# A change to a kernel

A Trainium2 kernel in raw Bass. Each change is traced through the code before it is run; then its result is given, and at the end why.

## The inputs

From the reference program:

~~~python
kernel_name = 'mk_xattn_ffn_d4_seqx_r8_913e8e'
~~~

The reference program's inputs, by name, type and shape:

~~~text
x: float32 [8, 256, 128]
ctx_1024: float32 [8, 64, 128]
L0_xattn_Wq: float32 [128, 128]
L0_xattn_Wkv: float32 [128, 16]
L0_xattn_Wo: float32 [128, 128]
L0_ffn_norm_g: float32 [128]
L0_ffn_norm_b: float32 [128]
L0_ffn_slot_g: float32 [128]
L0_ffn_slot_b: float32 [128]
L0_ffn_scale: float32 [1]
L0_ffn_slot_embeds: float32 [16, 64, 128]
L0_ffn_Wg: float32 [16, 128, 256]
L0_ffn_bg: float32 [16, 256]
L0_ffn_Wu: float32 [16, 128, 256]
L0_ffn_bu: float32 [16, 256]
L0_ffn_Wd: float32 [16, 256, 128]
L0_ffn_bd: float32 [16, 128]
L1_xattn_w_sim: float32 [384]
L1_xattn_b_sim: float32 [1]
L1_xattn_W_qv: float32 [512, 128]
L1_xattn_b_qv: float32 [128]
L1_ffn_gate_w: float32 [64, 128]
L1_ffn_gate_bias: float32 [64]
L1_ffn_Wg: float32 [64, 88, 128]
L1_ffn_Wu: float32 [64, 88, 128]
L1_ffn_Wd: float32 [64, 128, 88]
L1_ffn_Sg: float32 [176, 128]
L1_ffn_Su: float32 [176, 128]
L1_ffn_Sd: float32 [128, 176]
L2_xattn_Wq_w: float32 [128, 128]
L2_xattn_Wq_b: float32 [128]
L2_xattn_Wk_w: float32 [128, 128]
L2_xattn_Wk_b: float32 [128]
L2_xattn_Wv_w: float32 [128, 128]
L2_xattn_Wv_b: float32 [128]
L2_ffn_router_w: float32 [8, 128]
L2_ffn_w1: float32 [128, 1536]
L2_ffn_w2: float32 [1536, 128]
L3_xattn_Wk: float32 [128, 128]
L3_xattn_Wv: float32 [128, 128]
L3_xattn_bv: float32 [128]
L3_xattn_Wq: float32 [128, 128]
L3_xattn_bq: float32 [128]
L3_xattn_Wo: float32 [128, 128]
L3_xattn_bo: float32 [128]
L3_ffn_w1: float32 [512, 128]
L3_ffn_conv_w: float32 [512, 1, 3]
L3_ffn_conv_b: float32 [512]
L3_ffn_w2: float32 [128, 512]
~~~

## The kernel

This version passes the check below. Parts that the changes do not touch are left out, as marked.

~~~python
from contextlib import ExitStack
import concourse.bass as bass
from concourse import mybir
ALU = mybir.AluOpType
ACT = mybir.ActivationFunctionType
AX = mybir.AxisListType
F32 = mybir.dt.float32
BF16 = mybir.dt.bfloat16
F32R = mybir.dt.float32r
P = 128
B, N, D = 8, 256, 128
C = 64
T = B * N
# ... lines 14 to 40 left out
def build_program(nc, A, out):
    with ExitStack() as ctx:
# ... lines 43 to 92 left out
        xall = xw[:, 0:2 * T].rearrange("p (h t) -> p h t", h=2)
# ... lines 94 to 148 left out
        slotsT = carve(E0, B, S0)
# ... lines 150 to 276 left out
        xh_hi = sem("xh_hi")
        xh_lo = sem("xh_lo")
# ... lines 279 to 322 left out
        slots_sb = sem("slots_sb")
        eg_ready = sem("eg_ready")
        eu_ready = sem("eu_ready")
# ... lines 326 to 408 left out
        def later(step, k):
            return not isinstance(step, int) or step >= k
# ... lines 411 to 418 left out
        def norm_half(q, half):
            return xall[:, half, 512 * q:512 * q + 512]
# ... lines 421 to 424 left out
        def logit_part(b, c0, n):
            return PT[:, c0:c0 + n, bass.ds(b * N, N)]
        def shift_row(b):
            return xn[:, bass.ds(b * TB, TB), :].rearrange("p a n -> p (a n)")
# ... lines 429 to 459 left out
        def _(sp):
# ... lines 461 to 482 left out
            def load_egu(e, k, free):
                sp.wait_ge(wgu_lo, free)
                sp.dma_start(egu[:, k, :], A["egu"][bass.ds(e, 1), :, :].rearrange("a p n -> (a p) n")).then_inc(egu_in[k], 16)
            def load_edn(e, k, free):
                sp.wait_ge(ed_ready, free)
                sp.dma_start(edn[:, k, :], A["edn"][bass.ds(e, 1), :, :].rearrange("a p n -> (a p) n")).then_inc(edn_in[k], 16)
# ... lines 489 to 502 left out
            def load_gu(c, k, free):
                sp.wait_ge(wgu_lo, free + STEPS0)
                sp.dma_start(w1gu(k), A["w1"][bass.ds(c, 1), :, 0:2 * P].rearrange("a p n -> (a p) n")).then_inc(egu_in[k], 16)
            def load_dn(c, k, free):
                sp.wait_ge(wdn_lo, free)
                sp.dma_start(w1dn(k), A["w1"][bass.ds(c, 1), :, 2 * P:3 * P].rearrange("a p n -> (a p) n")).then_inc(edn_in[k], 16)
# ... lines 509 to 531 left out
        def _(pool):
# ... lines 533 to 560 left out
            def ln_power(L, g):
                s = slice(4 * g, 4 * g + 4)
                pool.wait_ge(ln_var, NG * L + g + 1)
                if applied_by_act(L, g):
                    pool.tensor_tensor(stats[:, s, 0], wide(zero[:, :], 4), mv[:, s, 0], ALU.subtract)
# ... lines 566 to 572 left out
                if applied_behind(L, g):
# ... lines 574 to 578 left out
                    then(pool.tensor_tensor(xn[:, s, :], X[:, s, :], wide(mv[:, s, 0:1], 4, D), ALU.subtract))
                    pool.tensor_tensor(xn[:, s, :], xn[:, s, :], wide(rstd[:, s].unsqueeze(2), 4, D), ALU.mult).then_inc(ln_xn, 1)
            def gate_up0_low(n, k, f):
                pool.wait_ge(wgu_hi, n + 1)
                pool.tensor_tensor(wgu_pair(f, 1), egu_part(k, f), wgu_pair(f, 0).bitcast(F32), ALU.subtract).then_inc(wgu_lo, 1)
            def experts0_low():
                gate_up0_low(0, 0, 0)
                def shifted(b, j):
# ... lines 587 to 589 left out
                    pool.tensor_tensor(part, part, wide(shift_row(b).unsqueeze(1), 2, N), ALU.subtract).then_inc(pt_shifted, 1)
                def expert_pair(i, last=False):
                    for k in range(2):
                        for f in range(2):
# ... lines 594 to 596 left out
                            if later(i, 1):
# ... lines 598 to 605 left out
            def gate_up1_low(c, slot):
                pool.wait_ge(wgu_hi, c + 1 + STEPS0)
                pool.tensor_tensor(wgu[:, slot, 1, :], w1gu(slot), wgu[:, slot, 0, :].bitcast(F32), ALU.subtract).then_inc(wgu_lo, 1)
            def down1_low(c, slot):
                pool.wait_ge(wdn_hi, c + 1)
                pool.tensor_tensor(wdn[:, slot, 1, :], w1dn(slot), wdn[:, slot, 0, :].bitcast(F32), ALU.subtract).then_inc(wdn_lo, 1)
            def hidden1_low(n, s):
                pool.wait_ge(hh_hi, n + 1)
                pool.tensor_tensor(hh[:, s % 4, 1, :], h1[:, s % 2, :], hh[:, s % 4, 0, :].bitcast(F32), ALU.subtract).then_inc(hh_lo, 1)
            def experts1_low():
# ... lines 616 to 620 left out
                for q in range(NG):
                    r = slice(4 * q, 4 * q + 4)
                    pool.wait_ge(rw_done, q + 1)
                    pool.tensor_copy(rw[:, r, 1, :], rw[:, r, 0, :]).then_inc(rw_twice, 1)
                for g in range(NG):
                    pool.wait_ge(sd_sb, g + 1)
                    r = slice(4 * g, 4 * g + 4)
                    pool.tensor_tensor(X[:, r, :], X[:, r, :], oT[:, 512 * g:512 * g + 512].rearrange("p (t d) -> p t d", t=4), ALU.add)
                def chunk_group(j, last=False):
                    for s in range(4 * RG):
# ... lines 631 to 634 left out
                        if later(j, 1) or s:
# ... lines 636 to 643 left out
            def hidden2_low(n):
                pool.wait_ge(hh_hi, DONE1 + n + 1)
                pool.tensor_tensor(hh[:, n % 4, 1, :], h2[:, n % 2, :], hh[:, n % 4, 0, :].bitcast(F32), ALU.subtract).then_inc(hh_lo, 1)
            def w2_low(part):
                c = slice(NC2 // 2 * part, NC2 // 2 * (part + 1))
                pool.wait_ge(wgu_hi, STEPS0 + NC1 + 1 + part)
                pool.tensor_tensor(w2r[:, 1, c], w2all[:, c], w2r[:, 0, c].bitcast(F32), ALU.subtract).then_inc(wgu_lo, 1)
# ... lines 651 to 653 left out
            def quantised_norm():
                def scaled(g):
                    s = slice(4 * g, 4 * g + 4)
                    pool.wait_ge(qi_done, 2 * g + 1)
                    pool.tensor_tensor(qa[:, s, :], xn[:, s, :], wide(qs3[:, s].unsqueeze(2), 4, D), ALU.mult).then_inc(ln_rstd, 1)
                for g in range(NG):
                    s = slice(4 * g, 4 * g + 4)
# ... lines 661 to 663 left out
                    then(pool.tensor_tensor(xn[:, s, :], X[:, s, :], wide(mv[:, s, 0:1], 4, D), ALU.subtract))
                    pool.tensor_tensor(xn[:, s, :], xn[:, s, :], wide(rstd[:, s].unsqueeze(2), 4, D), ALU.mult).then_inc(ln_xn, 1)
                    scaled(g)
            for L in range(LAYERS):
# ... lines 668 to 675 left out
                if L == 0:
# ... lines 677 to 698 left out
                    then(pool.tensor_tensor(slot_n, slot_raw, wide(srstd[:, 2, :].unsqueeze(2), ES // P, D), ALU.subtract))
# ... lines 700 to 708 left out
                if L == 1:
# ... lines 710 to 716 left out
                    pool.wait_ge(xh_lo, E0)
# ... lines 718 to 741 left out
                if L == 5:
                    pool.wait_ge(ln_xn, NG * 5 + NG)
                    for g in range(NG):
                        r = slice(512 * g, 512 * g + 512)
                        pool.wait_ge(xh_hi, E0 + NG + g + 1)
                        pool.tensor_tensor(norm_half(g, 1), xnT[:, r], norm_half(g, 0).bitcast(F32), ALU.subtract).then_inc(xh_lo, 1)
                    pool.wait_ge(rw_done, NG + 1)
                    w2_low(1)
                    experts2_low()
                if L == 6:
                    for k in range(3):
                        pool.wait_ge(w3_hi, k + 1)
                        pool.tensor_tensor(hh[:, k, 1, :], w3f[:, k, :], hh[:, k, 0, :].bitcast(F32), ALU.subtract).then_inc(w3_lo, 1)
        @block.scalar
        def _(act):
            def copy(dst, src):
                return act.activation(dst, src, ACT.Copy)
            def load_table(func):
                act.activation(unused[:, :], epst[:, 0:1], func)
            def ln_evac_group(L, g):
                act.wait_ge(ln_tp, NG * L + g + 1)
                dst = xnT[:, 512 * g:512 * g + 512]
                if L == 1:
                    ins = act.activation(dst, bank(LN_BANKS[1][g]), ACT.Identity, scale=cols[:, COL["norm_g"]:COL["norm_g"] + 1],
                                         bias=cols[:, COL["norm_b"]:COL["norm_b"] + 1])
                else:
                    ins = copy(dst, bank(ln_bank(L, g)))
                ins.then_inc(ln_xnT, 1)
            def ln_evac(L):
                for g in range(NG):
                    ln_evac_group(L, g)
            act.wait_ge(kv_mm, 1)
            copy(krep, bank(5)).then_inc(krep_done, 1)
            def token_rows(g):
                act.wait_ge(ln_tp, g + 1)
                copy(xnT[:, 512 * g:512 * g + 512], bank(4)).then_inc(ln_xnT, 1)
            def queries(g):
                act.wait_ge(q_mm, g + 1)
                act.activation(qT[:, 512 * g:512 * g + 512], bank(4), ACT.Copy, scale=float(HD) ** -0.5).then_inc(q_sb, 1)
            def weight_rows(u):
                act.wait_ge(et_ready, u + 1)
                if u >= 2:
                    act.wait_ge(av_ready, u - 1)
                copy(simET[:, u % 2, :], psum[:, 4:6, :].rearrange("p a n -> p (a n)")).then_inc(et_sb, 1)
            token_rows(0)
            queries(0)
            for t in range(NT + 3):
                g = (t + 2) // 4
                if t == 1:
                    act.wait_ge(kv_mm, 2)
                    act.wait_ge(consts, 2)
                    vps = psum[:, 6, 256:256 + B * HD].rearrange("p (b d) -> p b d", b=B)
                    for par in range(2):
                        for r in range(2):
                            at = 16 * par + HD * r
                            last = copy(vstrip[C * r:C * r + C, :, par, at:at + HD], vps[C * r:C * r + C])
                    last.then_inc(vstrip_done, 1)
                if t % 4 == 2 and t < NT - 2:
                    token_rows(g)
                    queries(g)
                if 1 <= t <= NT:
                    weight_rows(t - 1)
                if t < NT:
                    act.wait_ge(sim_used, t + 1)
                    if t >= 2:
                        act.wait_ge(et_ready, t - 1)
                    act.activation(simE[:, t % 2, :], simS[:, t % 2].rearrange("p h k -> p (h k)"), ACT.Exp).then_inc(exp_done, 1)
                if t == NT:
                    act.wait_ge(se_n, 2)
                    for g in range(2):
                        act.wait_ge(se_tp, g + 1)
                        act.activation(seT[:, 512 * g:512 * g + 512], bank(g), ACT.Identity, scale=slot_gs[:, 0:1], bias=slot_gs[:, 1:2])\
                            .then_inc(se_T, 1)
                    for g in range(2):
                        ln_evac_group(1, g)
            def bexp(k):
                act.wait_ge(bmax_done, k + 1)
                if k >= 4:
                    act.wait_ge(bT_ready, k - 3)
                for c in range(2):
                    last = act.activation(qb[:, k % 4, c, :], logit_part(k // 4, 2 * (k % 4) + c, 1).rearrange("p a n -> p (a n)"), ACT.Exp, scale=-1.0,
                                          bias=nmB[:, k % 4, c:c + 1], accum_out=sumB[:, k % 4, c:c + 1])
                last.then_inc(bexp_done, 1)
            def gate_up0_high(n, i, k, f):
                act.wait_ge(egu_in[k], i * 16 + 16)
# ... lines 827 to 832 stand in the diff
                               scale=cols[:, COL["norm_g"]:COL["norm_g"] + 1], bias=cols[:, COL["norm_b"]:COL["norm_b"] + 1])\
                    .then_inc(slots_sb, 1)
            bexp(0)
            bexp(1)
            bexp(2)
            for q in range(4 * B + 2):
                if q + 3 < 4 * B:
                    bexp(q + 3)
                if q in (4, 14):
                    ln_evac_group(1, 2 if q == 4 else NG - 1)
                if q == 4 * B - 4:
                    gate_up0_high(0, 0, 0, 0)
                if q == 4 * B - 2:
                    load_table(ACT.Gelu)
                if q >= 4 and q % 4 == 1:
# ... lines 848 to 853 stand in the diff
                    act.wait_ge(h0_done, n - 1)
                act.activation(gel[:, f, :], bank(f), ACT.Gelu, bias=ebias[:, bass.ds(e, 1), f:f + 1].rearrange("p a b -> p (a b)"))\
                    .then_inc(gelu_done, 1)
            def eo_evac(e, k, pairs_out=None):
                act.wait_ge(ed_ready, e * 2 + 2)
                if pairs_out is not None:
                    act.wait_ge(eoT_tp[1], pairs_out)
                act.activation(eoT[:, :, k, :], bank(4 + k).rearrange("p (b s) -> p b s", s=S0), ACT.Identity,
                               bias=ebias[:, bass.ds(e, 1), 4:5].rearrange("p a b -> p (a b)")).then_inc(eo_sb, 1)
            def row_evac(b):
                act.wait_ge(least_mm, b * 2 + 2)
                copy(shift_row(b), psum[:, 7, N:2 * N]).then_inc(row_sb, 1)
            def combine_exp(t):
                act.wait_ge(pt_shifted, 4 * (t // TB) + 4)
                part = PT[:, :, P * t:P * t + P]
                act.activation(part, part, ACT.Exp, scale=-1.0).then_inc(pt_sb, 1)
            def eo_low(c):
                act.wait_ge(eoT_tp[0], c + 1)
                copy(eo[:, bass.ds(c, 1), 0:4, 0:D].rearrange("p a b o -> p (a b) o"), bank(6).rearrange("p (b o) -> p b o", o=D)).then_inc(eo_tok[0], 1)
            def expert_pair(i, last=False):
                for k in range(2):
                    for f in range(2):
                        n = i * 4 + (2 * k + f)
                        if f == 0:
                            gate_up0_high(n + 1, i, k, 1)
                        elif k == 0:
                            gate_up0_high(n + 1, i, 1, 0)
# ... lines 881 to 886 stand in the diff
                            eo_low(i - 2)
                row_evac(i)
            expert_pair(0)
            expert_pair(1)
            with act.Fori(2, E0 // 2 - 1) as i:
                expert_pair(i)
            expert_pair(E0 // 2 - 1, True)
            load_table(ACT.Exp)
            eo_evac(E0 - 2, 0, E0 // 2 - 1)
            eo_evac(E0 - 1, 1)
            combine_exp(0)
            eo_low(E0 // 2 - 2)
            eo_low(E0 // 2 - 1)
            for t in range(1, NT):
                combine_exp(t)
            def sim_rows(q):
                act.wait_ge(simT_mm, q + 2)
                act.activation(simT[:, q, :], psum[:, q % 2, 0:N], ACT.Identity, bias=dw2T[:, q:q + 1]).then_inc(simT_sb, 1)
            ln_evac_group(2, 0)
            act.wait_ge(simT_mm, 1)
            act.activation(dw2T, psum[:, 0, 0:B // 2], ACT.Identity, bias=scal[:, 1:2]).then_inc(simT_sb, 1)
            act.wait_ge(simT_sb, 1)
            sim_rows(0)
            ln_evac_group(2, 1)
            sim_rows(1)
            ln_evac_group(2, 2)
            sim_rows(2)
            ln_evac_group(2, 3)
            sim_rows(3)
            for hf in range(2):
                act.wait_ge(sim_sub, hf + 1)
                act.activation(e1[:, 8 * hf:8 * hf + 8, :], s1[:, 8 * hf:8 * hf + 8, :], ACT.Exp).then_inc(sim_exp, 1)
            act.wait_ge(bt_max, 1)
            act.activation(bt[0:B, :], psum[0:B, 7, 0:N], ACT.Exp, bias=bsm[0:B, 0:1], accum_out=bsm[0:B, 1:2]).then_inc(bt_exp, 1)
            for hf in range(2):
                act.wait_ge(aT_tp, hf + 1)
                copy(aT[:, 2 * hf:2 * hf + 2, :], bank(4 + hf).rearrange("p (q n) -> p q n", q=2)).then_inc(aT_sb, 1)
            act.wait_ge(bt_tp, 2)
            copy(btT, psum[:, 7, 256:256 + TB * B]).then_inc(btT_sb, 1)
            for g in range(NG):
                act.wait_ge(hq_mm, g + 1)
                copy(hq_part(hqT, g), bank(HQ_BANKS[g]).rearrange("p (q n) -> p q n", q=2)).then_inc(hq_sb, 1)
            act.wait_ge(hc_mm, 1)
            copy(hcT, psum[:, 7, 288:288 + B]).then_inc(hc_sb, 1)
            for g in range(NG):
                r = slice(512 * g, 512 * g + 512)
                act.wait_ge(ln_tp, NG * 3 + g + 1)
                copy(xnT[:, r], bank(LN_BANKS[3][g])).then_inc(ln_xnT, 1)
                copy(norm_half(g, 0), bank(LN_BANKS[3][g])).then_inc(xh_hi, 1)
            act.wait_ge(x_done, 3 * NT)
            for hf in range(2):
                act.wait_ge(rl_mm, hf + 1)
                act.activation(sc1[:, 8 * hf:8 * hf + 8, :], bank(hf).rearrange("p (t e) -> p t e", e=E1), ACT.Sigmoid).then_inc(rl_sig, 1)
            def gate_up1_high(c, slot, loaded):
                act.wait_ge(egu_in[slot], loaded)
                if later(c, 2):
                    act.wait_ge(up_ready, c * NG - NG)
                copy(wgu[:, slot, 0, :], w1gu(slot)).then_inc(wgu_hi, 1)
            def down1_high(c, slot, loaded):
                act.wait_ge(edn_in[slot], loaded)
                if later(c, 2):
                    act.wait_ge(down_done, c * NG - NG)
                copy(wdn[:, slot, 0, :], w1dn(slot)).then_inc(wdn_hi, 1)
            def silu1(n, k):
                act.wait_ge(gate_ready, n + 1)
                if later(n, 2):
                    act.wait_ge(prod_done, n - 1)
                act.activation(sil[:, k, :], bank(k), ACT.Silu).then_inc(nl_done, 1)
            def hidden1_high(n, s):
                act.wait_ge(hid_done, n + 1)
                if later(n, 4):
                    act.wait_ge(down_done, n - 3)
                copy(hh[:, s % 4, 0, :], h1[:, s % 2, :]).then_inc(hh_hi, 1)
            gate_up1_high(0, 0, 8 * E0 + 16)
            down1_high(0, 0, 8 * E0 + 16)
            act.wait_ge(pool_made, 2)
            copy(selr[:, :, :], sel1)
            for m in range(2 * NG):
                act.wait_ge(sg_ready, m + 1)
                act.activation(silS[0:I1, m, :], psum[0:I1, 3 + m % 2, :], ACT.Silu)
                copy(uS[0:I1, m, :], psum[0:I1, 5 + m % 2, :]).then_inc(sil_s, 1)
            for g in range(NG):
                act.wait_ge(sd_ready, g + 1)
                copy(oT[:, 512 * g:512 * g + 512], bank(SD_BANKS[g])).then_inc(sd_sb, 1)
            silu1(0, 0)
            silu1(1, 1)
            for q in range(NG):
                act.wait_ge(rw_tp, q + 1)
                copy(rwr[:, 512 * q:512 * q + 512], bank(4 + q)).then_inc(rwr_hi, 1)
            for k in range(2 * RG):
                act.wait_ge(rb_mm, 2 * k + 1)
                copy(rwb[:, k // 2, 1024 * (k % 2):1024 * (k % 2) + 512], bank(4 + 2 * (k % 2))).then_inc(rb_sb[0], 1)
            def chunk_group1(j, last=False):
                for s in range(4 * RG):
                    if later(j, 1) or s >= 2:
# ... lines 982 to 984 left out
                    if later(j, 1) or s:
# ... lines 986 to 994 left out
            for q in range(NG):
# ... lines 996 to 998 left out
                copy(oT[:, 512 * q:512 * q + 512], bank(4 + q)).then_inc(o1_done, 1)
# ... lines 1000 to 1009 left out
            def pairs_evac(n, hf):
                act.wait_ge(e2_tp, 2 * n + hf + 1)
                copy(e2T[:, 512 * hf:512 * hf + 512], bank(PAIRS_T[n] + hf)).then_inc(e2_sb, 1)
            def values_evac(to, hf, count, k):
                act.wait_ge(v2_mm, count)
                copy(to[:, B // 2 * hf:B // 2 * (hf + 1), :].rearrange("p b d -> p (b d)"), bank(k)).then_inc(v2_sb, 1)
            def w2_high(part):
                c = slice(NC2 // 4 * part, NC2 // 4 * (part + 1))
                return copy(w2r[:, 0, c], w2all[:, c])
# ... lines 1019 to 1025 left out
            copy(kq2, bank(6)).then_inc(qk2_sb, 1)
# ... lines 1027 to 1045 left out
            copy(k3T, bank(6)).then_inc(qk2_sb, 1)
# ... lines 1047 to 1050 left out
            copy(kq3, bank(4)).then_inc(qk2_sb, 1)
            def tokens5(g):
                r = slice(512 * g, 512 * g + 512)
                act.wait_ge(ln_tp, NG * 5 + g + 1)
                copy(xnT[:, r], bank(LN_BANKS[5][g])).then_inc(ln_xnT, 1)
            def tokens5_high(g):
                copy(norm_half(g, 0), bank(LN_BANKS[5][g])).then_inc(xh_hi, 1)
# ... lines 1058 to 1073 left out
            def hidden2_high(n):
# ... lines 1075 to 1077 left out
                copy(hh[:, n % 4, 0, :], h2[:, n % 2, :]).then_inc(hh_hi, 1)
            def row2(k):
                act.wait_ge(rb_mm, NG * RG + k + 1)
                copy(cB[:, k // NG, 512 * (k % NG):512 * (k % NG) + 512], bank(4 + k % NG)).then_inc(rb_sb[0], 1)
            act.wait_ge(rw_tp, NG + 2)
            copy(cT[0:3 * E2, 1024:2048], bank(7).bitcast(BF16)[0:3 * E2, :]).then_inc(rw_sb[1], 1)
# ... lines 1084 to 1090 left out
            for q in range(NG):
# ... lines 1092 to 1094 left out
                copy(o2T[:, 512 * q:512 * q + 512], bank(4 + q)).then_inc(o2_sb, 1)
            def weights3_high(k):
                copy(hh[:, k, 0, :], w3f[:, k, :]).then_inc(w3_hi, 1)
# ... lines 1098 to 1111 left out
            copy(cbias, conv_bias).then_inc(w3_hi, 1)
# ... lines 1113 to 1120 left out
            def token_high(g):
                act.wait_ge(xq_tp, g + 1)
                copy(padded(0, g), bank(2 + g % 2).rearrange("p (b n) -> p b n", b=2)).then_inc(xq_hi, 1)
# ... lines 1124 to 1137 left out
            def integers_in(u):
                q, ks = STEPS3[u]
                c = slice(NC3 * ks[0], NC3 * (ks[-1] + 1))
# ... lines 1141 to 1143 left out
                copy(giT[:, q % 2, c].rearrange("p c n -> p (c n)"), step_bank(u).bitcast(BF16)[:, P * c.start:P * c.stop]).then_inc(gi_sb, 1)
# ... lines 1145 to 1184 left out
        def _(dve):
# ... lines 1186 to 1190 left out
            def ln_stats(L, g):
# ... lines 1192 to 1205 left out
                s = slice(4 * g, 4 * g + 4)
# ... lines 1207 to 1210 left out
            def ln_apply(L, g):
# ... lines 1212 to 1214 left out
                for t in range(4 * g, 4 * g + 4):
                    last = dve.tensor_scalar(xn[:, t, :], X[:, t, :], mv[:, t, 0:1], rstd[:, t:t + 1], ALU.subtract, ALU.mult)
# ... lines 1217 to 1227 left out
            def norm_low(L, g):
                dve.wait_ge(xh_hi, E0 + NG * (L // 2 - 1) + g + 1)
                dve.tensor_tensor(norm_half(g, 1), bank(LN_BANKS[L][g]), norm_half(g, 0).bitcast(F32), ALU.subtract).then_inc(xh_lo, 1)
            def output_groups(L, base):
                for g in range(NG):
                    r = slice(4 * g, 4 * g + 4)
# ... lines 1234 to 1236 left out
                    if g >= 1 and not applied_behind(L, g - 1) and not applied_by_act(L, g - 1):
                        ln_apply(L, g - 1)
            def token_scales(g):
                r = slice(4 * g, 4 * g + 4)
                dve.wait_ge(ln_xn, NG * 7 + g + 1)
                then(dve.tensor_reduce(am3[:, r], xn[:, r, :], AX.X, ALU.max, apply_absolute_value=True))
                then(dve.tensor_scalar(rs3[:, r], am3[:, r], 1.0 / 127.0, 1e-5 / 127.0, ALU.mult, ALU.max))
                dve.reciprocal(qs3[:, r], rs3[:, r]).then_inc(qi_done, 1)
            def token_integers(g):
                r = slice(4 * g, 4 * g + 4)
                dve.wait_ge(ln_rstd, NG * 7 + g + 1)
                then(dve.tensor_scalar(qa[:, r, :], qa[:, r, :], MAGIC, MAGIC + 127.0, ALU.add, ALU.min))
                dve.tensor_scalar(qa[:, r, :], qa[:, r, :], MAGIC - 128.0, MAGIC, ALU.max, ALU.subtract).then_inc(qi_done, 1)
            def token_low(g):
                dve.wait_ge(xq_hi, g + 1)
                dve.tensor_tensor(padded(1, g), bank(2 + g % 2).rearrange("p (b n) -> p b n", b=2), padded(0, g).bitcast(F32), ALU.subtract)\
                    .then_inc(xq_lo, 1)
            ln_stats(0, 0)
            ln_apply(0, 0)
            dve.wait_ge(krep_done, 1)
            dve.wait_ge(consts, 2)
            dve.tensor_tensor(kbd[:, 0], wide(krep[:, 0:C].unsqueeze(1), H0 // 2, C),
                              wide(rowmask[:, :].unsqueeze(2), H0 // 2, C), ALU.mult).then_inc(kbd_done[0], 1)
            ln_stats(0, 1)
            def bmax(k):
                dve.wait_ge(bl_ready, k + 1)
                if k >= 4:
                    dve.wait_ge(bexp_done, k - 3)
                for c in range(2):
                    last = dve.tensor_tensor_reduce(
                        out=logit_part(k // 4, 2 * (k % 4) + c, 1).rearrange("p a n -> p (a n)"), in0=psum[:, k % 3, N * c:N * c + N],
                        in1=wide(zero[:, :], N), scale=-1.0, scalar=3.0e38, op0=ALU.add, op1=ALU.min,
                        accum_out=nmB[:, k % 4, c:c + 1])
                last.then_inc(bmax_done, 1)
            for t in range(NT + 3):
                if t < NT:
                    dve.wait_ge(sim_ready, t + 1)
                    sim = psum[:, 2 * (t % 2):2 * (t % 2) + 2, :].rearrange("p a (h k) -> p (a h) k", k=C)
                    then(dve.tensor_reduce(mx0[:, t % 2, :], sim, AX.X, ALU.max))
                    if t >= 2:
                        dve.wait_ge(exp_done, t - 1)
                    dve.tensor_tensor(simS[:, t % 2], sim, wide(mx0[:, t % 2, :].unsqueeze(2), H0, C), ALU.subtract).then_inc(sim_used, 1)
                if t in (0, 2):
                    ln_stats(0, 2 + t // 2)
                if t == 5:
                    dve.wait_ge(w_slots, 16 * N_SLOTS)
                    dve.tensor_scalar(slot_gs[:, :], cols[:, COL["slot_g"]:COL["slot_g"] + 2], scal[:, 0:1], None, ALU.mult).then_inc(se_n, 1)
                if 2 <= t <= NT + 1:
                    u = t - 2
                    dve.wait_ge(av_ready, u + 1)
                    then(dve.reciprocal(rden0, psum[:, 6, P:2 * P]))
                    dve.tensor_tensor(y0T[:, u % 2, :], psum[:, 6, 0:P], rden0, ALU.mult).then_inc(y_ready, 1)
                if t >= 3:
                    u = t - 3
                    dve.wait_ge(out_ready, u + 1)
                    dve.tensor_tensor(X[:, u, :], X[:, u, :], psum[:, 7, 0:D], ALU.add).then_inc(x_done, 1)
                    norm_behind(1, u)
                if t == NT + 1:
                    bmax(0)
            def brec(k):
                dve.wait_ge(bexp_done, k + 1)
                if k >= 4:
                    dve.wait_ge(bnorm_done, k - 3)
                dve.reciprocal(recB[:, k % 4, :], sumB[:, k % 4, :]).then_inc(brec_done, 1)
            def qt_evac(b, j):
                k = 4 * b + j
                dve.wait_ge(bT_ready, k + 1)
                if b >= 1:
                    dve.wait_ge(slots_mm, 2 * b - 1 + j // 2)
                dve.tensor_copy(qt[:, :, N * j:N * j + N], bank(4 + j % 2).rearrange("p (a n) -> p a n", a=TB)).then_inc(qt_sb, 1)
            bmax(1)
            brec(0)
            bmax(2)
            for q in range(4 * B):
                if q + 1 < 4 * B:
                    brec(q + 1)
                qt_evac(q // 4, q % 4)
                if q + 3 < 4 * B:
                    bmax(q + 3)
                if q == 4:
# ... lines 1317 to 1330 stand in the diff
                if later(n, 2):
                    dve.wait_ge(ed_ready, n - 1)
                dve.scalar_tensor_tensor(h0[:, f, :], bank(2 + f), ebias[:, bass.ds(e, 1), 2 + f:3 + f].rearrange("p a b -> p (a b)"),
                                         gel[:, f, :], ALU.add, ALU.mult).then_inc(h0_done, 1)
            def eo_high(c):
                dve.wait_ge(eoT_tp[1], c + 1)
                dve.tensor_copy(eo[:, bass.ds(c, 1), 4:8, 0:D].rearrange("p a b o -> p (a b) o"), bank(7).rearrange("p (b o) -> p b o", o=D)).then_inc(eo_tok[1], 1)
            def least_logits(b):
                dve.tensor_tensor(least, logit_part(b, 0, 4), logit_part(b, 4, 4), ALU.min).then_inc(least_done, 1)
                dve.wait_ge(least_done, b * 4 + 1)
                dve.tensor_tensor(least[:, 0:2], least[:, 0:2], least[:, 2:4], ALU.min).then_inc(least_done, 1)
                dve.wait_ge(least_done, b * 4 + 2)
                dve.tensor_tensor(least1, least[:, 0, :], least[:, 1, :], ALU.min).then_inc(least_done, 1)
            def shift(b):
                dve.wait_ge(least_mm, b * 2 + 1)
                dve.tensor_reduce(shiftA, psum[:, 7, 0:N].rearrange("p (a n) -> p a n", a=TB), AX.X, ALU.min).then_inc(least_done, 1)
            def expert_pair(i, last=False):
                for k in range(2):
                    for f in range(2):
                        n = i * 4 + (2 * k + f)
                        hidden0(n, i * 2 + k, f)
# ... lines 1352 to 1365 stand in the diff
            expert_pair(1)
            with dve.Fori(2, E0 // 2 - 1) as i:
                expert_pair(i)
            expert_pair(E0 // 2 - 1, True)
            eo_high(E0 // 2 - 2)
            eo_high(E0 // 2 - 1)
            both = (w1f[:, :], w2f[:, :, :].rearrange("p c o -> p (c o)"))
            def weight_sums():
                dve.wait_ge(w_rest, 16 * (len(REST) + 1))
                for k in range(2):
                    last = dve.tensor_reduce(wsum[:, k:k + 1], both[k], AX.X, ALU.add, apply_absolute_value=True)
                last.then_inc(wsum_done, 1)
            def weight_scales():
                dve.wait_ge(wsum_mm, 1)
                then(dve.tensor_scalar(wm, psum[:, 1, 0:2], 1.0 / (D * HID3), 1e-5, ALU.mult, ALU.max))
                dve.reciprocal(wr, wm).then_inc(wq_done, 1)
            def integer_weights(part):
                k = part % 2
                if part < 2:
                    dve.wait_ge(wq_done, 1)
                    dve.tensor_scalar(both[k], both[k], wr[:, k:k + 1], MAGIC, ALU.mult, ALU.add).then_inc(wq_done, 1)
                elif part < 4:
                    dve.wait_ge(wq_done, k + 2)
                    dve.tensor_scalar(both[k], both[k], MAGIC + 1.0, MAGIC - 1.0, ALU.min, ALU.max).then_inc(wq_done, 1)
                elif part == 4:
                    dve.wait_ge(wq_done, 4)
                    dve.tensor_scalar(both[0], both[0], MAGIC, wm[:, 0:1], ALU.subtract, ALU.mult).then_inc(wq_done, 1)
            def layer3_weights(part):
                dve.wait_ge(wq_done, 6)
                if part < 3:
                    dve.wait_ge(conv_in, 32)
                    dve.tensor_tensor(w3f[:, part, :], both[0], convB[:, part, :], ALU.mult).then_inc(wq_done, 1)
                else:
                    dve.tensor_scalar(w2q.rearrange("p c o -> p (c o)"), both[1], MAGIC, None, ALU.subtract).then_inc(w3_made, 1)
            for t in range(NT):
                if t == NT // 2:
                    weight_sums()
                dve.wait_ge(comb_ready, t + 1)
                then(dve.reciprocal(rinvA[:, t:t + 1], psum[:, 2 + t % 4, D:D + 1]))
                dve.scalar_tensor_tensor(X[:, t, :], psum[:, 2 + t % 4, 0:D], rinvA[:, t:t + 1], X[:, t, :], ALU.mult, ALU.add)\
                    .then_inc(x_done, 1)
                norm_behind(2, t)
                if t == 1:
                    dve.wait_ge(w_rest, 16 * (len(REST) + 1))
                    dve.tensor_scalar(cw, ctxT[:, :], cols[:, COL["w_sim3"]:COL["w_sim3"] + 1], cols[:, COL["w_sim1"]:COL["w_sim1"] + 1],
                                      ALU.mult, ALU.add).then_inc(cw_done, 1)
                if t == 11:
                    weight_scales()
            for hf in range(2):
                r = slice(8 * hf, 8 * hf + 8)
                sim = bank(2 + hf).rearrange("p (t j) -> p t j", j=C)
                dve.wait_ge(sim_mm, hf + 1)
                then(dve.tensor_reduce(mx1[:, r], sim, AX.X, ALU.max))
                dve.tensor_copy(mx1b.rearrange("p (a q r) -> p q a r", a=TB, q=B // 2)[:, 2 * hf:2 * hf + 2],
                                mx1[:, r].rearrange("p (q a r) -> p q a r", q=2, a=TB))
                dve.tensor_tensor(s1[:, r, :], sim, wide(mx1[:, r].unsqueeze(2), 8, C), ALU.subtract).then_inc(sim_sub, 1)
            for hf in range(2):
                r = slice(8 * hf, 8 * hf + 8)
                dve.wait_ge(sim_exp, hf + 1)
                then(dve.tensor_reduce(den1[:, r], e1[:, r, :], AX.X, ALU.add))
                then(dve.reciprocal(rden1[:, r], den1[:, r]))
                dve.tensor_tensor(e1n[:, r, :], e1[:, r, :], wide(rden1[:, r].unsqueeze(2), 8, C), ALU.mult).then_inc(e1_norm, 1)
                if hf == 0:
                    dve.wait_ge(bt_tp, 1)
                    dve.tensor_reduce(bsm[0:B, 0:1], psum[0:B, 7, 0:N], AX.X, ALU.max, negate=True).then_inc(bt_max, 1)
            dve.wait_ge(bt_exp, 1)
            then(dve.reciprocal(bsm[0:B, 2:3], bsm[0:B, 1:2]))
            dve.tensor_scalar(btn[0:B, :], bt[0:B, :], bsm[0:B, 2:3], None, ALU.mult).then_inc(bt_norm, 1)
            for g in range(NG):
                dve.wait_ge(hq_sb, g + 1)
                dve.tensor_tensor(hq_part(xhT, g), hq_part(hqT, g), hq_part(xnT, g), ALU.mult).then_inc(xh_done, 1)
            def folded(b):
                if b == 0:
                    dve.wait_ge(hc_sb, 1)
                dve.scalar_tensor_tensor(wfold[:, b, :], wqv[:, 3, :], hcT[:, b:b + 1], wqv[:, 0, :], ALU.mult, ALU.add).then_inc(wfold_done, 1)
            folded(0)
            folded(1)
            dve.wait_ge(xbias_done, 1)
            for t in range(NT):
                dve.wait_ge(qv_ready, t + 1)
# ... lines 1446 to 1449 left out
            def routing():
                for hf in range(2):
                    r = slice(8 * hf, 8 * hf + 8)
# ... lines 1453 to 1462 left out
                for k in (2, 1):
                    x0, x1, y = slice(at, at + k), slice(at + k, at + 2 * k), slice(at + 2 * k, at + 3 * k)
# ... lines 1465 to 1490 left out
                for q in range(NG):
                    r = slice(4 * q, 4 * q + 4)
# ... lines 1493 to 1496 left out
            for q in range(NG):
                r = slice(512 * q, 512 * q + 512)
                dve.wait_ge(rwr_hi, q + 1)
                dve.tensor_tensor(rwr[E1:P, r], psum[E1:P, 4 + q, :], rwr[E1:P, r].bitcast(F32), ALU.subtract).then_inc(rwr_lo, 1)
# ... lines 1501 to 1504 left out
            def hidden1(n, s):
                k, own = s % 2, slice(512 * (s % 4), 512 * (s % 4) + 512)
# ... lines 1507 to 1510 left out
                if later(n, 2):
# ... lines 1512 to 1526 left out
            def softmax(n, hf):
                r = slice(8 * hf, 8 * hf + 8)
# ... lines 1529 to 1531 left out
                dve.tensor_tensor(s2[:, r, :], sim, wide(mx2[:, r].unsqueeze(2), 8, C), ALU.subtract).then_inc(sim_sub, 1)
            def denominators(n, hf):
                r = slice(8 * hf, 8 * hf + 8)
# ... lines 1535 to 1551 left out
            def two_best(hf):
                ts, r = range(8 * hf, 8 * hf + 8), slice(8 * hf, 8 * hf + 8)
# ... lines 1554 to 1570 left out
            then(dve.tensor_tensor(cw2, cw2, cpk[:, :, 0:E2], ALU.subtract))
            then(dve.tensor_copy(cpk[:, :, E2:2 * E2], cw2))
            then(dve.tensor_tensor(cw2, cw2, cpk[:, :, E2:2 * E2], ALU.subtract))
# ... lines 1574 to 1610 left out
            dve.tensor_tensor(cbias[C:P], conv_bias[C:P], cbias[C:P].bitcast(F32), ALU.subtract).then_inc(cb_lo, 1)
# ... lines 1612 to 1624 left out
            def quant_scale(u):
                q, ks = STEPS3[u]
                r = slice(2 * q + ks[0], 2 * q + ks[-1] + 1)
# ... lines 1628 to 1632 left out
            def integers(u):
# ... lines 1634 to 1639 left out
                dve.tensor_scalar(gi[:, q % 2, NC3 * ks[0]:NC3 * (ks[-1] + 1)].rearrange("p c n -> p (c n)"), own.rearrange("p t n -> p (t n)"),
                                  MAGIC - 128.0, MAGIC, ALU.max, ALU.subtract).then_inc(gi_done, 1)
# ... lines 1642 to 1675 left out
        def _(pe):
# ... lines 1677 to 1685 left out
            def ln_transpose(L, g):
# ... lines 1687 to 1698 left out
                if L == 3 and g == 3:
                    pe.wait_ge(ln_xnT, NG * L + 1)
                    pe.wait_ge(xh_lo, 1 + E0)
# ... lines 1702 to 1715 left out
            def similarities(t):
# ... lines 1717 to 1721 left out
                for r in range(2):
                    own = slice(C * r, C * r + C)
# ... lines 1724 to 1729 left out
            def values(u):
# ... lines 1731 to 1736 left out
                for k, w in enumerate((vstrip[:, b], ostrip)):
                    for par in range(2):
                        for j in range(4):
                            own, at = slice(32 * j, 32 * j + 32), P * (2 * j + par)
# ... lines 1741 to 1825 left out
            def slots_part(b, hf, a):
                if a == 0:
                    pe.wait_ge(qt_sb, 4 * b + 2 * hf + 2)
                    if b:
                        pe.wait_ge(slots_sb, 2 * (b - 1) + hf + 1)
# ... lines 1831 to 1847 left out
            def gate_up0(n, k, f):
                slots_e = slice(512 * k, 512 * k + 512)
                pe.wait_ge(wgu_lo, n + 1)
                if later(n, 2):
                    pe.wait_ge(gelu_done, n - 1)
                product(bank(f), lambda h: wgu[:, f, h, 0:P], lambda h: xall[:, h, slots_e]).then_inc(eg_ready, 1)
                if later(n, 2):
                    pe.wait_ge(h0_done, n - 1)
                product(bank(2 + f), lambda h: wgu[:, f, h, P:2 * P], lambda h: xall[:, h, slots_e]).then_inc(eu_ready, 1)
# ... lines 1857 to 1863 left out
            def least_T(b):
                pe.wait_ge(least_done, b * 4 + 3)
                if not later(b, 1):
                    pe.wait_ge(slots_sb, 2 * B)
                if later(b, 2):
# ... lines 1869 to 1877 left out
            def outputs_T(c):
# ... lines 1879 to 1881 left out
                for hf in range(2):
                    if later(c, 1):
# ... lines 1884 to 1887 left out
            def expert_pair(i):
                for k in range(2):
                    pe.wait_ge(xh_lo, i * 2 + (k + 1))
                    for f in range(2):
                        n = i * 4 + (2 * k + f)
                        gate_up0(n, k, f)
                        if later(i, 1) or k:
                            starts = f == 0 and (later(i, 2) or (later(i, 1) and k == 1))
# ... lines 1896 to 1900 left out
                if later(i, 1):
# ... lines 1902 to 1979 left out
            def attended(b):
                q, r = b // 2, b % 2
                pe.wait_ge(aT_sb, q // 2 + 1)
                own = slice(C * r, C * r + C)
# ... lines 1984 to 2025 left out
            def gate_up1(n, s, slot):
                q, k = s % 4, s % 2
                if later(n, 2):
                    pe.wait_ge(nl_done, n - 1)
                product(bank(k), lambda h: wgu[:, slot, h, 0:P], lambda h: norm_half(q, h)).then_inc(gate_ready, 1)
                if later(n, 2):
# ... lines 2032 to 2076 left out
            for m in range(2 * NG):
                if m == 0:
                    pe.wait_ge(xh_lo, NG + E0)
# ... lines 2080 to 2125 left out
            def attend(n, L, t, vals):
                b, own = t // TB, slice(C * (t % TB), C * (t % TB) + C)
# ... lines 2128 to 2182 left out
            pe.wait_ge(xh_hi, E0 + NG + 1)
            def up2(n):
# ... lines 2185 to 2189 left out
                else:
                    pe.wait_ge(xh_lo, E0 + NG + q + 1)
# ... lines 2192 to 2411 left out
~~~

## The check

Each version is built for the chip and then run in the instruction-level simulator with its race detector on. The run must end, and the outputs must be finite and agree with the reference within bounds. A version can fail by a data race, a semaphore race, a deadlock, NaN or inf, wrong values, a read of memory that it has not written, or a refusal by the build. The simulator fills memory that was never written with NaN and refuses most reads of bytes that still belong to an earlier tile.

## Change 1, to the kernel above

~~~diff
--- before.py
+++ after.py
@@ -827,6 +827,10 @@
                 if later(n, 2):
                     act.wait_ge(eu_ready, n - 1)
                 copy(wgu_pair(f, 0), egu_part(k, f)).then_inc(wgu_hi, 1)
+            def slot_high(e, k):
+                if later(e, 2):
+                    act.wait_ge(eu_ready, e * 2 - 2)
+                copy(xall[:, 0, 512 * k:512 * k + 512], slotsT[:, bass.ds(e, 1), :, :].rearrange("p a b s -> p (a b s)")).then_inc(xh_hi, 1)
             def slots_evac(b, hf):
                 act.wait_ge(slots_mm, 2 * b + hf + 1)
                 act.activation(slotsT[:, 8 * hf:8 * hf + 8, b, :], bank(6 + hf).rearrange("p (e s) -> p e s", s=S0), ACT.Identity,
@@ -848,6 +852,10 @@
                     slots_evac(q // 4 - 1, 1)
                 if q % 4 == 3 and q < 4 * B:
                     slots_evac(q // 4, 0)
+                if q == 4 * B:
+                    act.wait_ge(slots_sb, 2 * B - 1)
+                    slot_high(0, 0)
+                    slot_high(1, 1)
             def gelu(n, e, f):
                 act.wait_ge(eg_ready, n + 1)
                 if later(n, 2):
@@ -881,6 +889,8 @@
                         elif not last:
                             gate_up0_high(n + 1, i + 1, 0, 0)
                         gelu(n, i * 2 + k, f)
+                        if f and not last:
+                            slot_high(i * 2 + (k + 2), k)
                         if f == 0 and later(i, 1):
                             eo_evac(i * 2 + (k - 2), k, i - 1 if k == 0 and later(i, 2) else None)
                         if f == 0 and k == 0 and later(i, 2):
@@ -1317,14 +1327,11 @@
                     ln_stats(1, NG - 1)
                 if q == 10:
                     ln_apply(1, NG - 1)
-            def slot_halves(e, k):
-                if later(e, 2):
-                    dve.wait_ge(eu_ready, e * 2 - 2)
-                slots_e = slotsT[:, bass.ds(e, 1), :, :].rearrange("p a b s -> p (a b s)")
+            def slot_low(e, k):
                 r = slice(512 * k, 512 * k + 512)
-                dve.tensor_copy(xall[:, 0, r], slots_e).then_inc(xh_hi, 1)
                 dve.wait_ge(xh_hi, e + 1)
-                dve.tensor_tensor(xall[:, 1, r], slots_e, xall[:, 0, r].bitcast(F32), ALU.subtract).then_inc(xh_lo, 1)
+                dve.tensor_tensor(xall[:, 1, r], slotsT[:, bass.ds(e, 1), :, :].rearrange("p a b s -> p (a b s)"), xall[:, 0, r].bitcast(F32),
+                                  ALU.subtract).then_inc(xh_lo, 1)
             def hidden0(n, e, f):
                 dve.wait_ge(eu_ready, n + 1)
                 dve.wait_ge(gelu_done, n + 1)
@@ -1352,14 +1359,13 @@
                         if f and k == 0:
                             shift(i)
                         if f and not last:
-                            slot_halves(i * 2 + (k + 2), k)
+                            slot_low(i * 2 + (k + 2), k)
                         if f == 0 and k and not last:
                             least_logits(i + 1)
                         if f == 0 and k == 0 and later(i, 2):
                             eo_high(i - 2)
-            dve.wait_ge(slots_sb, 2 * B - 1)
-            slot_halves(0, 0)
-            slot_halves(1, 1)
+            slot_low(0, 0)
+            slot_low(1, 1)
             dve.wait_ge(slots_mm, 2 * B)
             least_logits(0)
             expert_pair(0)
~~~

### Trace

1. Hunks in order.
 - H1 adds ACT helper `slot_high(e, k)`: waits `eu_ready`, copies slotsT[e] into xall[:, 0, 512k:512k+512], increments `xh_hi`.
 - H2, ACT prologue at q == 4*B: wait `slots_sb` 2*B-1, then slot_high(0,0) and slot_high(1,1).
 - H3, ACT `expert_pair`: after `gelu`, when f and not last, slot_high(2i+k+2, k).
 - H4, DVE: `slot_halves` becomes `slot_low`. It loses the `eu_ready` wait and the high copy, and keeps the `xh_hi` wait and the subtract into xall[:, 1, r].
 - H5, DVE `expert_pair` calls `slot_low`; the DVE prologue loses its `slots_sb` wait. No PSUM bank or shape changes.

2. H1, operand legality. `copy` is `act.activation(dst, src, ACT.Copy)`. The destination is [P,512] of xall, which ACT already writes with `copy(norm_half(g, 0), ...)`. The source is slotsT sliced by `bass.ds(e, 1)`, flattened to 1*8*64 = 512 contiguous columns, since `slotsT = carve(E0, B, S0)` and a 512-column bank holds 8 experts, giving S0 = 64. ACT already uses a register-held `bass.ds(c, 1)` in `eo_low`. Both operands are in SBUF, so the form is legal. The value is x rounded to the destination type; the low half is taken from the stored high half, so the pair sums as before.

3. H2: can ACT wait on its own `slots_sb` without hanging? `for q in range(4 * B + 2)` runs q = 0..33. slots_evac(b,0) is at q = 4b+3, slots_evac(b,1) at q = 4b+5. At q = 31 comes (7,0), the 15th increment; at q = 33 comes (7,1), the 16th. At q = 32 the wait wants 15 and 15 are already issued ahead of it. It is reachable without the later evacuation.

4. H2: do those 15 cover the reads of experts 0 and 1? slots_evac(b,0) writes experts 0..7 for batch b. By count 15, all eight b are written for hf 0. Each increment comes from ACT, in queue order, so the value 15 means (7,0) has completed. A queue order alone would not be enough for a read after write on one engine, but the semaphore wait supplies completion.

5. Experts 8..15 need slots_evac(7,1), the 16th increment, and ACT never waits for 16 explicitly. Is slot_high(8, 0) ordered after that write? It is called at i = 3, k = 0, and waits `eu_ready` >= 14. PE's `least_T` has `if not later(b, 1): pe.wait_ge(slots_sb, 2 * B)`, and its result raises `least_mm`. ACT's own `row_evac(0)` waits `least_mm` >= 2 at the end of pair 0, ahead of every slot_high of e >= 4. The chain slots_sb 16 -> PE -> least_mm -> ACT closes it.

6. H1 and H3: write after read against PE. gate_up0(n, k, f) reads xall[:, h, 512k..] and its second product increments `eu_ready`. Expert e-2 occupies half k with n = 2(e-2) and 2(e-2)+1; the last use brings `eu_ready` to 2e-2, which is exactly `e * 2 - 2`.
 - First: i = 0, k = 0, e = 2, wait 2; PE steps n = 0, 1 are done.
 - i = 0, k = 1, e = 3, wait 4; steps 2, 3.
 - Middle: i = 4, k = 1, e = 11, wait 20; steps 18, 19.
 - Last: i = 6, k = 1, e = 15, wait 28; steps 26, 27.
 MATMULs complete in program order, as the Trainium skill says under TensorE, so the gate product of the same step is finished too.

7. Does ACT's write of xall[:, 0, r] overrun the DVE subtract of expert e-2, which reads the same bytes? That subtract raises `xh_lo` to e-1. PE does `pe.wait_ge(xh_lo, i * 2 + (k + 1))` before the expert's products: for expert e-2 this is e-1. So `eu_ready` 2e-2 implies the subtract has ended.

8. H4: slot_low writes xall[:, 1, r], read by PE for e-2, now with no direct `eu_ready` wait. `dve.wait_ge(xh_hi, e + 1)` needs ACT's copy of e, which itself waited `eu_ready` 2e-2. Moreover `hidden0(n, ...)` just before it, with f = 1 and n = 4i+2k+1, waits `eu_ready` n+1 = 4i+2k+2 = 2e-2. Two chains cover it.

9. Semaphore identity of `xh_hi`. Before, DVE made the first E0 increments and ACT the later ones. Now ACT makes all printed ones: 2 in the prologue, 2 each in pairs 0..6, in total 16 = E0. Values come in order of e: 1, 2, then 3 and 4 in pair 0, so `e + 1` names the right copy. Later consumers wait `E0 + NG * (L // 2 - 1) + g + 1`; at L = 3 that starts at E0 + 1, unchanged. One engine in order leaves no ambiguous increment.

10. H5: the removed DVE wait on `slots_sb` 15. slot_low(0,0) reads slotsT after `xh_hi` 1, which follows ACT's wait for 15. Then `dve.wait_ge(slots_mm, 2 * B)` stands as before. Nothing printed loses its order.

11. H3: does the new ACT wait close a cycle? At step n (f = 1), slot_high waits `eu_ready` n+1, after gelu(n) has been issued. PE's up product of step n needs `h0_done` n-1, that is hidden0(n-2), which needs gelu n-1 and `ed_ready` n-3, all earlier. In the next step, gate_up0_high(n+2) already has `act.wait_ge(eu_ready, n - 1)` with its argument n+2, thus n+1: the same value, taken before the change. Only `row_evac(i)` sits between at k = 1. It is delayed behind `eu_ready` 4i+4; its consumers are the `row_sb` wait of Pool's `shifted`, whose call stands under `if later(i, 1)`, though its index is left out, and the `row_sb` wait of PE's `outputs_T(i - 1)`, which comes after gate_up0(4i+3). PE's gate_up0(4i+3) would need to depend on row i to form a cycle; the printed `wgu_lo` chain does not show that.

12. DVE side of the cycle: slot_low(e) waits ACT's slot_high(e), which waits PE's step n. DVE has already issued hidden0(n), so PE's later needs `h0_done` n-1 are met. In the last pair, `not last` skips both calls, so counts match: 16 copies and 16 subtracts.

13. First write to xall in the prologue. Before, DVE wrote it after its own loop, hence after qt_evac(7,3) and `bT_ready` 32. Now ACT may write at slots_sb 15, where PE guarantees `bT_ready` 32 but only `qt_sb` 30. Could xall columns 0..1023 alias something still used by DVE, Pool or PE for k = 30, 31? The carving of `xw` (lines 43 to 92, 94 to 148) is left out. ACT's own bexp(31) waited bmax 32 and so `bl_ready` 32, which frees the logit operands. qt is read by slots part (7,1), which the old wait of 15 did not cover either. The remaining candidate is qt, which qt_evac may still be writing for k = 30, 31; no printed line places it in xall. This stays a residual risk.

14. Weighing. The riskiest printed access is ACT's copy over xall half k while PE or DVE may still read it; `act.wait_ge(eu_ready, e * 2 - 2)` closes it, with PE's `xh_lo` wait covering DVE. The self-read of slotsT for experts 8..15 is closed by `row_evac(0)`. The one open item is the hidden aliasing of xall at q = 32, a possible data race and not a shown one. The forecast is that the version passes.

Verdict before the run: it passes the check (chance of passing: 82 in 100).

### Result

The version passed the check. It also gave the right result on a Trainium2 chip.

## Why change 1 passed

A near version failed with a semaphore race:

~~~text
SemaphoreRace: Activation (I-1314) increments semaphore 119:xh_hi from 2 to 3 and is not ordered after DVE (I-3157)'s wait for it >= 2, which can be met by DVE (I-3155) (incremented it to 2) and also by this update: on hardware the wait may pass after either.
~~~

From that version to this one:

~~~diff
--- before.py
+++ after.py
@@ -828,4 +828,8 @@
                     act.wait_ge(eu_ready, n - 1)
                 copy(wgu_pair(f, 0), egu_part(k, f)).then_inc(wgu_hi, 1)
+            def slot_high(e, k):
+                if later(e, 2):
+                    act.wait_ge(eu_ready, e * 2 - 2)
+                copy(xall[:, 0, 512 * k:512 * k + 512], slotsT[:, bass.ds(e, 1), :, :].rearrange("p a b s -> p (a b s)")).then_inc(xh_hi, 1)
             def slots_evac(b, hf):
                 act.wait_ge(slots_mm, 2 * b + hf + 1)
@@ -849,4 +853,8 @@
                 if q % 4 == 3 and q < 4 * B:
                     slots_evac(q // 4, 0)
+                if q == 4 * B:
+                    act.wait_ge(slots_sb, 2 * B - 1)
+                    slot_high(0, 0)
+                    slot_high(1, 1)
             def gelu(n, e, f):
                 act.wait_ge(eg_ready, n + 1)
@@ -855,7 +863,4 @@
                 act.activation(gel[:, f, :], bank(f), ACT.Gelu, bias=ebias[:, bass.ds(e, 1), f:f + 1].rearrange("p a b -> p (a b)"))\
                     .then_inc(gelu_done, 1)
-            def slot_high(e, k):
-                act.wait_ge(eu_ready, e * 2 - 2)
-                copy(xall[:, 0, 512 * k:512 * k + 512], slotsT[:, bass.ds(e, 1), :, :].rearrange("p a b s -> p (a b s)")).then_inc(xh_hi, 1)
             def eo_evac(e, k, pairs_out=None):
                 act.wait_ge(ed_ready, e * 2 + 2)
@@ -1323,10 +1328,4 @@
                 if q == 10:
                     ln_apply(1, NG - 1)
-            def slot_halves(e, k):
-                slots_e = slotsT[:, bass.ds(e, 1), :, :].rearrange("p a b s -> p (a b s)")
-                r = slice(512 * k, 512 * k + 512)
-                dve.tensor_copy(xall[:, 0, r], slots_e).then_inc(xh_hi, 1)
-                dve.wait_ge(xh_hi, e + 1)
-                dve.tensor_tensor(xall[:, 1, r], slots_e, xall[:, 0, r].bitcast(F32), ALU.subtract).then_inc(xh_lo, 1)
             def slot_low(e, k):
                 r = slice(512 * k, 512 * k + 512)
@@ -1366,7 +1365,6 @@
                         if f == 0 and k == 0 and later(i, 2):
                             eo_high(i - 2)
-            dve.wait_ge(slots_sb, 2 * B - 1)
-            slot_halves(0, 0)
-            slot_halves(1, 1)
+            slot_low(0, 0)
+            slot_low(1, 1)
             dve.wait_ge(slots_mm, 2 * B)
             least_logits(0)
~~~

The change could most easily have broken at the handover of `xh_hi` from DVE to ACT. Expert 1's `dve.wait_ge(xh_hi, e + 1)` needs 2, while `slot_high(2, 0)` waits only for `eu_ready` 2. PE reaches that after expert 0's two steps, which need only `xh_lo` 1, so nothing orders ACT's third increment after DVE's wait for 2.

The near version shows the consequence. Its DVE prologue called `slot_halves(0, 0)` and `slot_halves(1, 1)`, which raised `xh_hi` to 1 and 2 from DVE, while ACT raised it from 2 to 3. The message names that mix: the wait for 2 can be met by DVE's I-3155 or by ACT's I-1314. The wait I-3157 is likely the one in `slot_halves(1, 1)`.

In the passing version `slot_high(0, 0)` and `slot_high(1, 1)` move to ACT and DVE runs only `slot_low`. All first 16 increments come from one engine, whose queue the Trainium skill's PSUM page calls strict FIFO, so a value of at least 2 always includes expert 1's copy. The rule against a wait that increments of two unordered engines can meet comes from the message. `act.wait_ge(eu_ready, e * 2 - 2)` separately keeps the copy off a half still being read.

The trace in hindsight. The forecast was right. Step 9 decided it: all 16 increments come from ACT in expert order, so `e + 1` names the right copy; that is the very property the near version lacked. Steps 6 to 8 closed the reuse of each half.

Step 13 left possible aliasing of `xall` at q = 32 open, because the carving is left out; the run with the race detector reported no such conflict. Step 11 left the `row_sb` path open on left-out Pool lines; the run ended, so no deadlock arose there.

To carry over. When part of a producer moves to another engine, check that every increment of its semaphore moves with it, the prologue's included. If two engines still increment it, each later increment that could also meet a wait that did not count it must be ordered after that wait, or after the increments that the wait counted.
